# Recommendation model: table lookups, pairwise dot products, three-layer MLP

A Trainium2 kernel in raw Bass, and a series of changes to it. Each change is traced through the code, then its result is given.

The batch of 512 runs as four tiles of 128 samples. Six small tables stay in SBUF and are looked up by one-hot matmuls on three bf16 parts of each table; the other twenty are gathered by indirect DMA in five groups of four, transposed on the tensor engine by `turn` into `t_bank`, and copied into the double-buffered `xT` by the vector engine (even groups after tile 0) or the scalar engine (odd groups, and all groups of tile 0). For each tile `interact` forms every sample's 27 by 27 products in `prod`, the vector and scalar engines pick the 351 pairs, and `mlp` adds the pair products to the dense term in `bank[0]` and `bank[1]` and runs the remaining layers. The groups of the next tile, except groups 3 and 4 of the last tile, are turned at places of the current tile that the list `FILL` names, and all three engines follow that list. Every hand-over is ordered by a counted semaphore, such as `s_tr`, `s_pack`, `s_prod` and `s_l1`.

## The inputs

The reference program's inputs, by name, type and shape:

~~~text
r_dense_features: float32 [512, 128]
ids: int32 [512, 26]
tbl_0: float32 [12500, 128]
tbl_1: float32 [12500, 128]
tbl_2: float32 [1000, 128]
tbl_3: float32 [125000, 128]
tbl_4: float32 [1250, 128]
tbl_5: float32 [12500, 128]
tbl_6: float32 [1250, 128]
tbl_7: float32 [12500, 128]
tbl_8: float32 [1250, 128]
tbl_9: float32 [12500, 128]
tbl_10: float32 [1000, 128]
tbl_11: float32 [12500, 128]
tbl_12: float32 [1000, 128]
tbl_13: float32 [1000, 128]
tbl_14: float32 [1250, 128]
tbl_15: float32 [1000, 128]
tbl_16: float32 [1000, 128]
tbl_17: float32 [12500, 128]
tbl_18: float32 [1250, 128]
tbl_19: float32 [12500, 128]
tbl_20: float32 [1250, 128]
tbl_21: float32 [1250, 128]
tbl_22: float32 [1250, 128]
tbl_23: float32 [1250, 128]
tbl_24: float32 [1000, 128]
tbl_25: float32 [1000, 128]
W_top1: float32 [607, 512]
b_top1: float32 [512]
W_top2: float32 [512, 256]
b_top2: float32 [256]
W_top3: float32 [256, 1]
~~~

## The kernel

This version passes the check below.

~~~python
from contextlib import ExitStack
import numpy as np
import concourse.bass as bass
from concourse import mybir
F32 = mybir.dt.float32
F16 = mybir.dt.float16
BF16 = mybir.dt.bfloat16
I32 = mybir.dt.int32
ALU = mybir.AluOpType
ACT = mybir.ActivationFunctionType
P = 128
BATCH = 512
D = 128
TABLES = 26
SLOTS = TABLES + 1
SLOT_PITCH = 32
HID1, HID2 = 512, 256
TILES = BATCH // P
RESIDENT = 6
GATHERED = TABLES - RESIDENT
GROUP = 4
LOAD_GROUPS = [range(f, min(f + GROUP, GATHERED)) for f in range(0, GATHERED, GROUP)]
NG = len(LOAD_GROUPS)
ROWS_PER_PART = 8
MAX_RESIDENT_ROWS = 2048
KEPT = 3
QUADS = 4
MATMULS = P // QUADS
HALF = (SLOTS - 1) // 2
ROW_PITCH = 40
K_ROWS = 9
K_PAIRS = K_ROWS * HALF
K_TILES = SLOTS // K_ROWS
AFTER_DENSE, AFTER_PAIRS, AFTER_LAYER1, AFTER_LAYER2 = range(4)
FILL = [[[0], [1], [2], [3, 4]]] * (TILES - 2) + [[[0], [1], [2], []]]
LOOKUPS = [(0, 0, 4, 0), (1, 0, 4, 1), (2, 0, 4, 0), (3, 0, 3, 1), (4, 0, 3, 0), (5, 0, 2, 1),
           (5, 2, 3, 1), (3, 3, 4, 1), (4, 3, 4, 0), (5, 3, 4, 1)]
EARLY_GROUPS = {2: [0, 1, 2, 3], 3: [4]}
AT_END = {0: 6, 1: 7}
BEFORE_GROUP = {3: 8, 4: 9}
WARM_UP = 9
B1, B2, W3, ROW_ID = 0, HID1 // P, HID1 // P + HID2 // P, HID1 // P + 2 * (HID2 // P)
N_COLS = ROW_ID + ROWS_PER_PART
def build(nc, dense_t, ids, resident_ids, resident, gathered, w1_pairs, w1_dense, w2, columns, out):
    part_rows = resident[0].shape[0] // ROWS_PER_PART
    assert all(t.shape[0] == part_rows * ROWS_PER_PART <= MAX_RESIDENT_ROWS for t in resident)
    assert part_rows <= P
    with ExitStack() as ctx:
        def sb(name, shape, dt=F32):
            return ctx.enter_context(nc.sbuf_tensor(name, shape, dt))
        def sem(name):
            return ctx.enter_context(nc.semaphore(name))
        ids_sb = sb("ids_sb", [P, TILES, GATHERED], I32)
        emb = sb("emb", [P, 2, GATHERED, D])
        ident = sb("ident", [P, P])
        table = sb("table", [part_rows, RESIDENT, ROWS_PER_PART * D])
        rest = sb("rest", [part_rows, KEPT, ROWS_PER_PART * D])
        low = sb("low", [part_rows, KEPT, ROWS_PER_PART, D], BF16)
        ids_i = sb("ids_i", [part_rows, RESIDENT, BATCH], I32)
        ids_h = sb("ids_h", [part_rows, 2, BATCH], F16)
        mask = sb("mask", [part_rows, KEPT, ROWS_PER_PART, BATCH], BF16)
        known = sb("known", [D, 1 + RESIDENT, BATCH])
        xT = sb("xT", [D, 2, MATMULS, QUADS, SLOT_PITCH])
        inter_s = sb("inter_s", [P, SLOTS * (ROW_PITCH + 1) + 1])
        pairs_s = sb("pairs_s", [P, K_TILES, K_PAIRS])
        pairs = sb("pairs", [P, K_TILES, P])
        w1p_sb = sb("w1p_sb", [P, K_TILES, HID1])
        w1d_sb = sb("w1d_sb", [P, 2, HID1])
        w1_sum = sb("w1_sum", [P, HID1])
        w2_sb = sb("w2_sb", [P, HID1 // P, HID2])
        col_sb = sb("col_sb", [P, N_COLS])
        h1 = sb("h1", [P, HID1 // P, P])
        h2 = sb("h2", [P, HID2 // P, P])
        first = sb("first", [1, 2])
        y_row = sb("y_row", [1, BATCH])
        prod = ctx.enter_context(nc.psum_tensor("prod", [P, MATMULS, SLOT_PITCH], F32))
        half_bank = [prod[:, h * MATMULS // 2:(h + 1) * MATMULS // 2, :].rearrange("p j g -> p (j g)")
                     for h in range(2)]
        bank = [ctx.enter_context(nc.psum_tensor(f"bank{i}", [P, 512], F32)) for i in range(6)]
        t_bank = [bank[3], bank[4], bank[5], bank[0], bank[1]]
        pt_bank = [bank[2], half_bank[0], half_bank[1]]
        l1_bank = [bank[0], bank[1]]
        l2_bank = half_bank
        y_bank = bank[2]
        s_ids = sem("s_ids")
        s_idb = [sem(f"s_idb{r}") for r in range(RESIDENT)]
        s_table = [sem(f"s_table{r}") for r in range(RESIDENT)]
        s_dense = sem("s_dense")
        s_w1p = sem("s_w1p")
        s_w1d = sem("s_w1d")
        s_w2 = sem("s_w2")
        s_col = sem("s_col")
        s_gather = [[sem(f"s_gather{b}_{g}") for g in range(NG)] for b in range(2)]
        s_first = sem("s_first")
        s_zero = sem("s_zero")
        s_ident = sem("s_ident")
        s_pad = sem("s_pad")
        s_w1sum = sem("s_w1sum")
        s_idh = sem("s_idh")
        s_mask = sem("s_mask")
        s_rest = sem("s_rest")
        s_low = sem("s_low")
        s_look = sem("s_look")
        s_known = sem("s_known")
        s_tr = sem("s_tr")
        s_pack = [sem(f"s_pack{g}") for g in range(NG)]
        s_pack_end = sem("s_pack_end")
        s_pack_known = sem("s_pack_known")
        s_prod = sem("s_prod")
        s_blk = sem("s_blk")
        s_wrap = sem("s_wrap")
        s_pick_dve = sem("s_pick_dve")
        s_pick_act = sem("s_pick_act")
        s_ptr = sem("s_ptr")
        s_pair_dve = sem("s_pair_dve")
        s_pair_act = sem("s_pair_act")
        s_l1 = sem("s_l1")
        s_h1_act = sem("s_h1_act")
        s_h1_dve = sem("s_h1_dve")
        s_l2 = sem("s_l2")
        s_h2_act = sem("s_h2_act")
        s_h2_dve = sem("s_h2_dve")
        s_l3 = sem("s_l3")
        s_y = sem("s_y")
        s_out = sem("s_out")
        blocks = inter_s[:, 0:SLOTS * ROW_PITCH].rearrange("s (g f) -> s g f", f=ROW_PITCH)
        def upper_halves(words):
            return words.bitcast(BF16).rearrange("p (k d two) -> p k d two", k=ROWS_PER_PART, two=2)[:, :, :, 1]
        def by_row(words):
            return words.rearrange("p (k d) -> p k d", k=ROWS_PER_PART)
        def partners(k):
            first = (ROW_PITCH + 1) * K_ROWS * k + 1
            rows = inter_s[:, first:first + K_ROWS * (ROW_PITCH + 1)]
            return rows.rearrange("s (g f) -> s g f", g=K_ROWS)[:, :, 0:HALF]
        def picked(k):
            return pairs_s[:, k, :].rearrange("s (g f) -> s g f", g=K_ROWS)
        def slots(t, first, n):
            return xT[:, t % 2, :, :, first:first + n].rearrange("d j q f -> d q j f")
        def pack(t, g, half=None):
            n = len(LOAD_GROUPS[g])
            js = slice(0, MATMULS) if half is None else slice(half * MATMULS // 2, (half + 1) * MATMULS // 2)
            return (slots(t, 1 + RESIDENT + LOAD_GROUPS[g].start, n)[:, :, js, :],
                    t_bank[g][:, 0:n * P].rearrange("d (f q j) -> d q j f", f=n, q=QUADS)[:, :, js, :])
        def look_dst(n):
            _, first, end, b = LOOKUPS[n]
            return half_bank[b][:, 0:(end - first) * P]
        def lookups_for(t):
            return max(n + 1 for n, (_, first, end, _) in enumerate(LOOKUPS) if first <= t < end)
        def lookups_before(t):
            return RESIDENT + sum(t > u for u in AT_END) + (len(BEFORE_GROUP) if t == TILES - 1 else 0)
        block = ctx.enter_context(nc.Block())
        @block.sync
        def _(sp):
            sp.dma_start(ids_sb[:], ids.rearrange("(t s) f -> s t f", s=P)).then_inc(s_ids, 16)
            for r in range(RESIDENT):
                if r >= 1:
                    sp.dma_start(ids_i[:, r, :], resident_ids[r].partition_broadcast(part_rows)).then_inc(s_idb[r], 16)
                sp.dma_start(table[:, r, :], resident[r].rearrange("(p k) d -> p (k d)", k=ROWS_PER_PART)
                             ).then_inc(s_table[r], 16)
            sp.dma_start(known[:, 0, :], dense_t).then_inc(s_dense, 16)
            sp.dma_start(w1d_sb[:], w1_dense.rearrange("(c p) n -> p c n", p=P)).then_inc(s_w1d, 16)
            sp.dma_start(w1p_sb[0:K_PAIRS], w1_pairs.rearrange("(k p) n -> p k n", p=K_PAIRS)).then_inc(s_w1p, 16)
            sp.dma_start(w2_sb[:], w2.rearrange("(c p) n -> p c n", p=P)).then_inc(s_w2, 16)
            sp.wait_ge(s_y, TILES)
            sp.dma_start(out.rearrange("b o -> o b"), y_row[:]).then_inc(s_out, 16)
            sp.wait_ge(s_out, 16)
        @block.gpsimd
        def _(pool):
            nc.gpsimd.memset(ident[:], 0.0).then_inc(s_zero, 1)
            pool.wait_ge(s_zero, 1)
            nc.gpsimd.affine_select(out=ident[:], in_=ident[:], compare_op=ALU.not_equal, fill=1.0, base=0,
                                    pattern=[[-1, P]], channel_multiplier=1).then_inc(s_ident, 1)
            for b in range(2):
                nc.gpsimd.memset(xT[:, b, :, :, SLOTS:SLOT_PITCH], 0.0).then_inc(s_pad, 1)
            pool.wait_ge(s_ids, 16)
            for t in range(TILES):
                for g in range(NG):
                    if t >= 2:
                        pool.wait_ge(s_tr, NG * (t - 2) + g + 1)
                    for f in LOAD_GROUPS[g]:
                        nc.gpsimd.indirect_dma_start(
                            out=emb[:, t % 2, f, :], out_offset=None, in_=gathered[f],
                            in_offset=bass.IndirectOffsetOnAxis(ap=ids_sb[:, t, f:f + 1], axis=0),
                        ).then_inc(s_gather[t % 2][g], 16)
        @block.tensor
        def _(pe):
            def look_up(n):
                r, first, end, b = LOOKUPS[n]
                samples = slice(first * P, end * P)
                before = [m for m in range(n) if LOOKUPS[m][3] == b]
                if before:
                    pe.wait_ge(s_known, before[-1] + 1)
                pe.wait_ge(s_table[r], 16)
                for part in range(3):
                    if part == 1:
                        pe.wait_ge(s_rest, r + 1)
                    if part == 2:
                        pe.wait_ge(s_low, r + 1)
                    src = [upper_halves(table[:, r, :]), upper_halves(rest[:, r % KEPT, :]), low[:, r % KEPT]][part]
                    for k in range(ROWS_PER_PART):
                        if part == 0:
                            pe.wait_ge(s_mask, r * ROWS_PER_PART + k + 1)
                        mm = nc.tensor.matmul(look_dst(n), src[:, k, :], mask[:, r % KEPT, k, samples],
                                              start=(part == 0 and k == 0),
                                              stop=(part == 2 and k == ROWS_PER_PART - 1))
                mm.then_inc(s_look, 1)
            def turn(t, g):
                if t >= 1 and g in (3, 4):
                    pe.wait_ge((s_h1_act, s_h1_dve)[g - 3], t)
                pe.wait_ge(s_gather[t % 2][g], (t // 2 + 1) * 16 * len(LOAD_GROUPS[g]))
                for i, f in enumerate(LOAD_GROUPS[g]):
                    mm = nc.tensor.transpose(t_bank[g][:, i * P:(i + 1) * P],
                                             emb[:, t % 2, f, :], ident[:])
                mm.then_inc(s_tr, 1)
            def fill(t, place):
                for g in FILL[t][place] if t + 1 < TILES else ():
                    turn(t + 1, g)
            def interact(t):
                pe.wait_ge(s_pad, 2)
                pe.wait_ge(s_pack_known, t + 2)
                for g in range(NG):
                    pe.wait_ge(s_pack[g], t + 1)
                for i in range(MATMULS):
                    if i == MATMULS // 2:
                        pe.wait_ge(s_pack_end, t + 1)
                        pe.wait_ge(s_known, lookups_before(t))
                    for q in range(QUADS):
                        x = xT[:, t % 2, i, q, :]
                        mm = nc.tensor.matmul(prod[SLOT_PITCH * q:SLOT_PITCH * (q + 1), i, 0:SLOTS],
                                              x, x[:, 0:SLOTS], start=True, stop=True)
                mm.then_inc(s_prod, 1)
            def mlp(t):
                pe.wait_ge(s_w1sum, 1)
                pe.wait_ge(s_w1p, 16)
                def layer1(n, weights, x, last):
                    return nc.tensor.matmul(l1_bank[n // 2][:, (n % 2) * P:(n % 2 + 1) * P],
                                            weights[:, n * P:(n + 1) * P], x,
                                            start=(weights is w1_sum and n % 2 == 0), stop=last,
                                            skip_group_check=True)
                for n in range(HID1 // P):
                    layer1(n, w1_sum, known[:, 0, t * P:(t + 1) * P], False)
                fill(t, AFTER_DENSE)
                for k in range(K_TILES):
                    if k == K_TILES - 1:
                        pe.wait_ge(s_pick_dve, t + 1)
                    else:
                        pe.wait_ge(s_pick_act, t * 2 + k + 1)
                    if k == 0 and t >= 1:
                        pe.wait_ge(s_y, t)
                    nc.tensor.transpose(pt_bank[k][0:K_PAIRS, 0:P], pairs_s[:, k, :], ident[:]).then_inc(s_ptr, 1)
                    if k == 0:
                        fill(t, AFTER_PAIRS)
                pe.wait_ge(s_pair_act, t * 2 + 1)
                for n in range(HID1 // P):
                    layer1(n, w1p_sb[0:K_PAIRS, 0, :], pairs[0:K_PAIRS, 0, :], False)
                for n in range(HID1 // P):
                    for k in range(1, K_TILES):
                        if n == 0 and k == 1:
                            pe.wait_ge(s_pair_act, t * 2 + 2)
                        elif n == 0:
                            pe.wait_ge(s_pair_dve, t + 1)
                        mm = layer1(n, w1p_sb[0:K_PAIRS, k, :], pairs[0:K_PAIRS, k, :], k == K_TILES - 1)
                    if n % 2:
                        mm.then_inc(s_l1, 1)
                fill(t, AFTER_LAYER1)
                pe.wait_ge(s_w2, 16)
                for half in range(2):
                    pe.wait_ge((s_h1_act, s_h1_dve)[half], t + 1)
                    for m in range(HID2 // P):
                        for c in (2 * half, 2 * half + 1):
                            mm = nc.tensor.matmul(l2_bank[m][:, 0:P], w2_sb[:, c, m * P:(m + 1) * P], h1[:, c, :],
                                                  start=(c == 0), stop=(c == HID1 // P - 1))
                        if half == 1:
                            mm.then_inc(s_l2, 1)
                fill(t, AFTER_LAYER2)
                for m in range(HID2 // P):
                    pe.wait_ge((s_h2_act, s_h2_dve)[m], t + 1)
                    mm = nc.tensor.matmul(y_bank[0:1, 0:P], col_sb[:, W3 + m:W3 + m + 1], h2[:, m, :],
                                          start=(m == 0), stop=(m == HID2 // P - 1))
                mm.then_inc(s_l3, 1)
            pe.wait_ge(s_ident, 1)
            for _ in range(WARM_UP):
                nc.tensor.matmul(half_bank[1][:, 0:P], ident[:], ident[:], start=True, stop=True)
            for r in range(RESIDENT):
                look_up(r)
                for g in EARLY_GROUPS.get(r, ()):
                    turn(0, g)
            for t in range(TILES):
                interact(t)
                mlp(t)
                if t + 2 == TILES:
                    for g in range(3, NG):
                        look_up(BEFORE_GROUP[g])
                        turn(t + 1, g)
                elif t + 1 < TILES:
                    look_up(AT_END[t])
        @block.vector
        def _(dve):
            def pack_group(t, g):
                dve.wait_ge(s_tr, t * NG + g + 1)
                if t >= 2:
                    dve.wait_ge(s_prod, t - 1)
                if g < NG - 1:
                    nc.vector.tensor_copy(*pack(t, g)).then_inc(s_pack[g], 1)
                else:
                    nc.vector.tensor_copy(*pack(t, g, 0)).then_inc(s_pack[g], 1)
                    nc.vector.tensor_copy(*pack(t, g, 1)).then_inc(s_pack_end, 1)
            def fill(t, place):
                for g in FILL[t][place] if t + 1 < TILES else ():
                    if g % 2 == 0:
                        pack_group(t + 1, g)
            nc.vector.memset(first[:], 0.0).then_inc(s_first, 1)
            dve.wait_ge(s_col, 16)
            for r in range(RESIDENT):
                dve.wait_ge(s_idh, r + 1)
                if r >= KEPT:
                    dve.wait_ge(s_look, r - KEPT + 1)
                for k in range(ROWS_PER_PART):
                    nc.vector.tensor_scalar(mask[:, r % KEPT, k, :], ids_h[:, r % 2, :],
                                            col_sb[0:part_rows, ROW_ID + k:ROW_ID + k + 1], None,
                                            ALU.is_equal).then_inc(s_mask, 1)
                dve.wait_ge(s_table[r], 16)
                nc.vector.tensor_tensor(by_row(rest[:, r % KEPT, :]), by_row(table[:, r, :]),
                                        upper_halves(table[:, r, :]), ALU.subtract).then_inc(s_rest, 1)
                dve.wait_ge(s_rest, r + 1)
                nc.vector.tensor_tensor(low[:, r % KEPT], by_row(rest[:, r % KEPT, :]),
                                        upper_halves(rest[:, r % KEPT, :]), ALU.subtract).then_inc(s_low, 1)
            dve.wait_ge(s_w1d, 16)
            nc.vector.tensor_tensor(w1_sum[:], w1d_sb[:, 0, :], w1d_sb[:, 1, :], ALU.add).then_inc(s_w1sum, 1)
            for t in range(TILES):
                dve.wait_ge(s_prod, t + 1)
                if t >= 1:
                    dve.wait_ge(s_pick_act, t * 2)
                for rows in (slice(0, K_ROWS), slice(K_ROWS, SLOTS)):
                    nc.vector.transpose(blocks[:, rows, 0:MATMULS],
                                        prod[:, :, rows].rearrange("p j g -> p g j")).then_inc(s_blk, 1)
                dve.wait_ge(s_blk, 2 * t + 2)
                nc.vector.tensor_copy(blocks[:, SLOTS - HALF:SLOTS, SLOTS:SLOTS + HALF],
                                      blocks[:, SLOTS - HALF:SLOTS, 0:HALF]).then_inc(s_wrap, 1)
                dve.wait_ge(s_wrap, t + 1)
                nc.vector.tensor_copy(picked(2), partners(2)).then_inc(s_pick_dve, 1)
                fill(t, AFTER_DENSE)
                dve.wait_ge(s_ptr, t * K_TILES + 3)
                nc.vector.tensor_copy(pairs[0:K_PAIRS, 2, :], pt_bank[2][0:K_PAIRS, 0:P]).then_inc(s_pair_dve, 1)
                dve.wait_ge(s_l1, t * 2 + 2)
                for n in (2, 3):
                    last = nc.vector.tensor_scalar(h1[:, n, :], l1_bank[1][:, (n - 2) * P:(n - 1) * P],
                                                   col_sb[:, B1 + n:B1 + n + 1], 0.0, ALU.add, ALU.max)
                last.then_inc(s_h1_dve, 1)
                fill(t, AFTER_LAYER1)
                dve.wait_ge(s_l2, t * 2 + 2)
                nc.vector.tensor_scalar(h2[:, 1, :], l2_bank[1][:, 0:P], col_sb[:, B2 + 1:B2 + 2], 0.0,
                                        ALU.add, ALU.max).then_inc(s_h2_dve, 1)
                fill(t, AFTER_LAYER2)
                if t + 2 == TILES:
                    pack_group(t + 1, NG - 1)
        @block.scalar
        def _(act):
            def pack_group(t, g):
                act.wait_ge(s_tr, t * NG + g + 1)
                if t >= 2:
                    act.wait_ge(s_prod, t - 1)
                nc.scalar.copy(*pack(t, g)).then_inc(s_pack[g], 1)
            def fill(t, place):
                for g in FILL[t][place] if t + 1 < TILES else ():
                    if g % 2 == 1:
                        pack_group(t + 1, g)
            def pack_known(t, n):
                act.wait_ge(s_known, RESIDENT - 1 if t == 0 else lookups_for(t))
                if t >= 2:
                    act.wait_ge(s_prod, t - 1)
                nc.scalar.copy(slots(t, 0, n),
                               known[:, 0:n, t * P:(t + 1) * P].rearrange("d f (q j) -> d q j f", q=QUADS)
                               ).then_inc(s_pack_known, 1)
            def keep(n):
                r, first, end, _ = LOOKUPS[n]
                act.wait_ge(s_look, n + 1)
                nc.scalar.copy(known[:, 1 + r, first * P:end * P], look_dst(n)).then_inc(s_known, 1)
            act.dma_start(ids_i[:, 0, :], resident_ids[0].partition_broadcast(part_rows)).then_inc(s_idb[0], 16)
            act.dma_start(col_sb[:], columns).then_inc(s_col, 16)
            act.wait_ge(s_first, 1)
            nc.scalar.activation(first[0:1, 1:2], first[0:1, 0:1], ACT.Relu)
            for r in range(RESIDENT):
                act.wait_ge(s_idb[r], 16)
                if r >= 2:
                    act.wait_ge(s_mask, (r - 1) * ROWS_PER_PART)
                nc.scalar.copy(ids_h[:, r % 2, :], ids_i[:, r, :]).then_inc(s_idh, 1)
                if 2 <= r < RESIDENT - 1:
                    keep(r - 2)
            for r in range(RESIDENT - 3, RESIDENT - 1):
                for g in EARLY_GROUPS.get(r - 1, ()):
                    act.wait_ge(s_tr, g + 1)
                    nc.scalar.copy(*pack(0, g, 0 if g == NG - 1 else None)).then_inc(s_pack[g], 1)
                    if g == NG - 1:
                        nc.scalar.copy(*pack(0, g, 1)).then_inc(s_pack_end, 1)
                keep(r)
            act.wait_ge(s_dense, 16)
            pack_known(0, RESIDENT)
            act.wait_ge(s_look, RESIDENT)
            nc.scalar.copy(slots(0, RESIDENT, 1), look_dst(RESIDENT - 1)[:, 0:P].rearrange(
                "d (f q j) -> d q j f", f=1, q=QUADS)).then_inc(s_pack_known, 1)
            keep(RESIDENT - 1)
            for t in range(TILES):
                for k in (0, 1):
                    if k == 0:
                        act.wait_ge(s_blk, 2 * t + 1)
                    else:
                        act.wait_ge(s_wrap, t + 1)
                    nc.scalar.copy(picked(k), partners(k)).then_inc(s_pick_act, 1)
                    act.wait_ge(s_ptr, t * K_TILES + k + 1)
                    nc.scalar.copy(pairs[0:K_PAIRS, k, :], pt_bank[k][0:K_PAIRS, 0:P]).then_inc(s_pair_act, 1)
                fill(t, AFTER_PAIRS)
                act.wait_ge(s_l1, t * 2 + 1)
                for n in (0, 1):
                    last = nc.scalar.activation(h1[:, n, :], l1_bank[0][:, n * P:(n + 1) * P], ACT.Relu,
                                                bias=col_sb[:, B1 + n:B1 + n + 1])
                last.then_inc(s_h1_act, 1)
                if t + 2 < TILES:
                    pack_known(t + 1, 1 + RESIDENT)
                act.wait_ge(s_l2, t * 2 + 1)
                nc.scalar.activation(h2[:, 0, :], l2_bank[0][:, 0:P], ACT.Relu,
                                     bias=col_sb[:, B2:B2 + 1]).then_inc(s_h2_act, 1)
                fill(t, AFTER_LAYER2)
                act.wait_ge(s_l3, t + 1)
                nc.scalar.copy(y_row[0:1, t * P:(t + 1) * P], y_bank[0:1, 0:P]).then_inc(s_y, 1)
                if t + 2 == TILES:
                    keep(BEFORE_GROUP[3])
                    pack_group(t + 1, 3)
                    keep(BEFORE_GROUP[4])
                    pack_known(t + 1, 1 + RESIDENT)
                elif t + 1 < TILES:
                    keep(AT_END[t])
def kernel(**inputs):
    import concourse.bacc as bacc
    from concourse.bass_utils import run_bass_kernel_spmd
    tables = [np.asarray(inputs[f"tbl_{f}"]) for f in range(TABLES)]
    by_size = sorted(range(TABLES), key=lambda f: tables[f].shape[0])
    small = sorted(by_size[:RESIDENT])
    large = sorted(by_size[RESIDENT:])
    feature = [0] + [f + 1 for f in small + large]
    row_of = {}
    for a in range(SLOTS):
        for b in range(a + 1, SLOTS):
            row_of[a, b] = D + len(row_of)
    order = []
    for g in range(SLOTS):
        for k in range(1, HALF + 1):
            a, b = feature[g], feature[(g + k) % SLOTS]
            order.append(row_of[min(a, b), max(a, b)])
    w1 = np.asarray(inputs["W_top1"])
    last = w1.shape[0] - D
    ids = np.asarray(inputs["ids"])
    columns = [np.asarray(inputs[name]).reshape(-1, P).T for name in ("b_top1", "b_top2", "W_top3")]
    row_id = np.arange(P * ROWS_PER_PART, dtype=np.float32).reshape(P, ROWS_PER_PART)
    arrays = {
        "dense_t": np.asarray(inputs["r_dense_features"]).T,
        "ids": ids[:, large],
        "resident_ids": ids[:, small].T,
        **{f"tbl_{f}": tables[f] for f in range(TABLES)},
        "w1_pairs": w1[order],
        "w1_dense": np.concatenate([w1[:D], w1[last:]]),
        "w2": inputs["W_top2"],
        "columns": np.concatenate(columns + [row_id], axis=1),
    }
    nc = bacc.Bacc("TRN2", target_bir_lowering=False, num_devices=1)
    sent, aps = {}, {}
    for name, a in arrays.items():
        a = np.ascontiguousarray(a)
        sent[f"in_{name}"] = a
        aps[name] = nc.dram_tensor(f"in_{name}", a.shape, mybir.dt.from_np(a.dtype), kind="ExternalInput").ap()
    out = nc.dram_tensor("out_y", (BATCH, 1), F32, kind="ExternalOutput").ap()
    build(nc, aps["dense_t"], aps["ids"], aps["resident_ids"], [aps[f"tbl_{f}"] for f in small],
          [aps[f"tbl_{f}"] for f in large], aps["w1_pairs"], aps["w1_dense"], aps["w2"], aps["columns"], out)
    r = run_bass_kernel_spmd(nc, [sent], core_ids=[0])
    return r.results[0]["out_y"]
~~~

## The check

Each version is built for the chip and then run in the instruction-level simulator with its race detector on. The run must end, and the outputs must be finite and agree with the reference within bounds. A version can fail by a data race (a PSUM bank conflict among them), a semaphore race, a deadlock, NaN or inf, wrong values, a read of memory that it has not written, or a refusal by the build. The simulator fills memory that was never written with NaN and refuses most reads of bytes that still belong to an earlier tile.

## Change 1, to the kernel above

~~~diff
--- before.py
+++ after.py
@@ -31,8 +31,9 @@
 K_ROWS = 9
 K_PAIRS = K_ROWS * HALF
 K_TILES = SLOTS // K_ROWS
-AFTER_DENSE, AFTER_PAIRS, AFTER_LAYER1, AFTER_LAYER2 = range(4)
-FILL = [[[0], [1], [2], [3, 4]]] * (TILES - 2) + [[[0], [1], [2], []]]
+AMONG_PRODUCTS, AFTER_DENSE, AFTER_PAIRS, AFTER_LAYER1, AFTER_LAYER2 = range(5)
+BETWEEN = [8, 17, 25]
+FILL = [[[0], [1], [], [2], [3, 4]]] * (TILES - 2) + [[[], [0], [1], [2], []]]
 LOOKUPS = [(0, 0, 4, 0), (1, 0, 4, 1), (2, 0, 4, 0), (3, 0, 3, 1), (4, 0, 3, 0), (5, 0, 2, 1),
            (5, 2, 3, 1), (3, 3, 4, 1), (4, 3, 4, 0), (5, 3, 4, 1)]
 EARLY_GROUPS = {2: [0, 1, 2, 3], 3: [4]}
@@ -215,6 +216,18 @@
             def fill(t, place):
                 for g in FILL[t][place] if t + 1 < TILES else ():
                     turn(t + 1, g)
+            def layer1(n, weights, x, last):
+                return nc.tensor.matmul(l1_bank[n // 2][:, (n % 2) * P:(n % 2 + 1) * P],
+                                        weights[:, n * P:(n + 1) * P], x,
+                                        start=(weights is w1_sum and n % 2 == 0), stop=last,
+                                        skip_group_check=True)
+            def between(t, place):
+                if place == 1:
+                    fill(t, AMONG_PRODUCTS)
+                pe.wait_ge(s_w1sum, 1)
+                for n in range(HID1 // P):
+                    if n // 2 == place // 2 and place != 1:
+                        layer1(n, w1_sum, known[:, 0, t * P:(t + 1) * P], False)
             def interact(t):
                 pe.wait_ge(s_pad, 2)
                 pe.wait_ge(s_pack_known, t + 2)
@@ -224,21 +237,15 @@
                     if i == MATMULS // 2:
                         pe.wait_ge(s_pack_end, t + 1)
                         pe.wait_ge(s_known, lookups_before(t))
+                    if i in BETWEEN:
+                        between(t, BETWEEN.index(i))
                     for q in range(QUADS):
                         x = xT[:, t % 2, i, q, :]
                         mm = nc.tensor.matmul(prod[SLOT_PITCH * q:SLOT_PITCH * (q + 1), i, 0:SLOTS],
                                               x, x[:, 0:SLOTS], start=True, stop=True)
                 mm.then_inc(s_prod, 1)
             def mlp(t):
-                pe.wait_ge(s_w1sum, 1)
                 pe.wait_ge(s_w1p, 16)
-                def layer1(n, weights, x, last):
-                    return nc.tensor.matmul(l1_bank[n // 2][:, (n % 2) * P:(n % 2 + 1) * P],
-                                            weights[:, n * P:(n + 1) * P], x,
-                                            start=(weights is w1_sum and n % 2 == 0), stop=last,
-                                            skip_group_check=True)
-                for n in range(HID1 // P):
-                    layer1(n, w1_sum, known[:, 0, t * P:(t + 1) * P], False)
                 fill(t, AFTER_DENSE)
                 for k in range(K_TILES):
                     if k == K_TILES - 1:
@@ -328,6 +335,7 @@
             dve.wait_ge(s_w1d, 16)
             nc.vector.tensor_tensor(w1_sum[:], w1d_sb[:, 0, :], w1d_sb[:, 1, :], ALU.add).then_inc(s_w1sum, 1)
             for t in range(TILES):
+                fill(t, AMONG_PRODUCTS)
                 dve.wait_ge(s_prod, t + 1)
                 if t >= 1:
                     dve.wait_ge(s_pick_act, t * 2)
@@ -401,6 +409,7 @@
                 "d (f q j) -> d q j f", f=1, q=QUADS)).then_inc(s_pack_known, 1)
             keep(RESIDENT - 1)
             for t in range(TILES):
+                fill(t, AFTER_DENSE)
                 for k in (0, 1):
                     if k == 0:
                         act.wait_ge(s_blk, 2 * t + 1)
~~~

The change moves the `w1_sum` products from `mlp` into the `interact` loop at the steps in `BETWEEN`, and moves earlier the turns of some groups of the next tile. Two things are to be checked: whether `bank[0]` and `bank[1]` have been emptied by `pack` before `layer1` writes them, and whether every group in the new `FILL` is packed exactly once by its engine without a circular wait.

`t_bank` places group 3 in `bank[0]` and group 4 in `bank[1]`, which are also `l1_bank`. `between` writes `n` 0 and 1 into `bank[0]` at `i` = 8, and `n` 2 and 3 into `bank[1]` at `i` = 25. Before its loop `interact` waits `pe.wait_ge(s_pack[g], t + 1)` for all five groups, which covers the whole copy out of `bank[0]`. Group 4 leaves in two halves; the second raises `s_pack_end`, awaited at `i` = 16. Both banks are emptied first.

For `t` 0 and 1 the vector engine's calls meet groups 0, 2 and 4, and the scalar engine's calls meet 1 and 3. For `t` = 2 they meet 0 and 2, and 1; the `t + 2 == TILES` branches pack 3 and 4. Each group is packed once.

The vector engine's opening wait, `s_tr` at 5(t+1)+1, is raised at `i` = 17; up to there the tensor engine needs only counts raised at the start or in earlier tiles, `s_w1sum`, raised before the vector engine's tile loop, and the gather, which waits for no turn later than `turn(t - 1, 0)`. The scalar engine's, 5(t+1)+2, is raised right after the products, behind `s_w1p` and the gather. No circle forms.

Verdict: it passes the check.

Result: the version passed the check.

## Change 2, on top of change 1

~~~diff
--- before.py
+++ after.py
@@ -245,7 +245,15 @@
                                               x, x[:, 0:SLOTS], start=True, stop=True)
                 mm.then_inc(s_prod, 1)
             def mlp(t):
+                pe.wait_ge(s_w1sum, 1)
                 pe.wait_ge(s_w1p, 16)
+                def layer1(n, weights, x, last):
+                    return nc.tensor.matmul(l1_bank[n // 2][:, (n % 2) * P:(n % 2 + 1) * P],
+                                            weights[:, n * P:(n + 1) * P], x,
+                                            start=(weights is w1_sum and n % 2 == 0), stop=last,
+                                            skip_group_check=True)
+                for n in range(HID1 // P):
+                    layer1(n, w1_sum, known[:, 0, t * P:(t + 1) * P], False)
                 fill(t, AFTER_DENSE)
                 for k in range(K_TILES):
                     if k == K_TILES - 1:
~~~

The change puts the wait on `s_w1sum`, a local `layer1` and the four `w1_sum` products back at the start of `mlp`, while those in `between` stay. Two things are to be checked: whether each `l1_bank` column holds the dense term exactly once when the pair products are added, and whether no engine still needs other contents of `bank[0]` and `bank[1]` at that point.

By the start of `mlp`, `between` has left dense terms of `n` 0 and 1 in `bank[0]` and of `n` 2 and 3 in `bank[1]`. The repeated products carry `start=(weights is w1_sum and n % 2 == 0)`, true for `n` 0 and 2. The Trainium skill's PSUM page states that such a matmul clears the written-bits, not the data, of its whole 2 KiB bank on the quadrants it writes, here all four, and overwrites its own columns. `n` = 0 therefore replaces columns 0 to 127; `n` = 1, without `start`, finds clear bits at 128 to 255 and overwrites too. `n` 2 and 3 do the same in `bank[1]`. The three pair products of each `n` then add to one dense term.

The readers of these banks for this tile wait for `s_l1` at 2t+1 and 2t+2, raised only by the last pair products of `n` 1 and 3. The copies of groups 3 and 4 were awaited through `s_pack[3]` and `s_pack_end`. `turn(t + 1, 0)` writes `bank[3]`. No engine needs what is overwritten.

Verdict: it passes the check.

Result: the version passed the check.

## Change 3, on top of change 1

~~~diff
--- before.py
+++ after.py
@@ -226,7 +226,7 @@
                     fill(t, AMONG_PRODUCTS)
                 pe.wait_ge(s_w1sum, 1)
                 for n in range(HID1 // P):
-                    if n // 2 == place // 2 and place != 1:
+                    if n % 2 == place // 2 and place != 1:
                         layer1(n, w1_sum, known[:, 0, t * P:(t + 1) * P], False)
             def interact(t):
                 pe.wait_ge(s_pad, 2)
~~~

The change selects the `w1_sum` products in `between` by `n % 2` in place of `n // 2`, so `n` 0 and 2 run at the first place and 1 and 3 at the last. Two things are to be checked: whether in each `l1_bank` the `start` product precedes the other column's product, and whether `pack(t, NG - 1, 1)` has finished reading `bank[1]` before `layer1` writes there.

`n % 2 == place // 2` gives `n` 0 and 2 at `i` = 8 and `n` 1 and 3 at `i` = 25. The two `start` products are `n` 0 and 2, one per bank, and the Trainium skill's PSUM page has matmuls start and complete in program order. Between the two places come only products into `prod` and, for `t` 0 and 1, `turn(t + 1, 0)` into `bank[3]`. The `start` product precedes the other column in both banks.

`bank[1]` is `t_bank[4]`. For tile 1 the vector engine copies it twice: `pack(t, g, 0)` raises `s_pack[4]`, then `pack(t, g, 1)` raises `s_pack_end`. Before its loop the tensor engine waits for `s_pack[4]` at 2, the first copy only; `pe.wait_ge(s_pack_end, t + 1)` stands at `i` = 16. At `i` = 8 `n` = 2 writes columns 0 to 127 of `bank[1]`, and no wait passed by then is raised by the second copy or anything behind it.

That copy reads the same bank on all 128 partitions, including half of those columns. The write and the read are unordered: a data race, and on a chip a bank collision.

Verdict: it fails with a data race.

Result: the version failed with a data race.

~~~text
PsumBankConflict: PSUM bank conflict (core 0): PE WRITE(bank1) and the earlier DVE READ(bank1) both use PSUM bank 3, partitions 0-31, and nothing orders them: the earlier instruction is DVE instruction #74 and engine PE is only synchronized with DVE instructions through #73. Two engines may not access one 2048-byte PSUM bank within the same 32-partition quadrant at the same time, reads included and whether or not their bytes overlap (here partitions 0-127 on DVE and 0-127 on PE): the bank is one single-ported RAM per partition and the hardware does not arbitrate. On trn2 the NEFF runs to completion and NRT reports TRAINIUM_NC_ERROR_TYPE_PSUM_COLLISION (NRT_EXEC_COMPLETED_WITH_ERR, code 1004), a colliding read can return corrupted data and a colliding Activation or DVE write is mostly dropped; measured for every pairing of a PE write, an Activation read or write and a DVE read or write in one block, clean across quadrants and across banks. Order the two with a semaphore wait, or put them on different banks. (neuron-cc's scheduler fences such pairs, in a pass concourse does not run; Tile serializes the accesses to each PSUM bank.)
[cut]
~~~

## Change 4, on top of change 1

~~~diff
--- before.py
+++ after.py
@@ -335,7 +335,6 @@
             dve.wait_ge(s_w1d, 16)
             nc.vector.tensor_tensor(w1_sum[:], w1d_sb[:, 0, :], w1d_sb[:, 1, :], ALU.add).then_inc(s_w1sum, 1)
             for t in range(TILES):
-                fill(t, AMONG_PRODUCTS)
                 dve.wait_ge(s_prod, t + 1)
                 if t >= 1:
                     dve.wait_ge(s_pick_act, t * 2)
~~~

The change removes the call `fill(t, AMONG_PRODUCTS)` from the start of the vector engine's tile loop. Two things are to be checked: whether `s_pack[0]` still reaches `t + 1` for every tile on which `interact` waits, and whether `t_bank[0]` is copied into `xT` before the tensor engine's `turn` next writes that bank.

`FILL[0]` and `FILL[1]` list group 0 only under `AMONG_PRODUCTS`. The vector engine's remaining `fill` calls meet groups 2 and 4 there, and the scalar engine's `fill` takes odd groups only. `s_pack[0]` thus gets 1 from tile 0's early copy and nothing for tile 1, while `interact(1)` waits for 2. The next increment is `pack_group(3, 0)`, which the vector engine meets in its pass `t` = 2.

`t_bank[0]` is `bank[3]`. `turn(1, 0)` fills it at `i` = 17 of `interact(0)`, and no engine copies it, so slots 7 to 10 of tile 1's half of `xT` stay unwritten. The next `turn` into the bank, and the products that would read those slots, stand behind that same wait, so the wait is met first.

The circle is short. The tensor engine stands before the products of `interact(1)`, needing `s_pack[0]` at 2. The vector engine, done with tile 0, opens tile 1 with `dve.wait_ge(s_prod, t + 1)`, needing 2 and seeing 1; the second increment belongs to the last product of `interact(1)`. Neither moves.

Verdict: it deadlocks.

Result: the version deadlocked.

~~~text
DeadlockException: Deadlock detected!
simulate(): machine quiescent with 5 timeline(s) still parked — deadlock:
  Core 0: PE waits for DVE, DVE waits for PE.
  Core 0: PE is stuck at I-831 (EventSemaphore, just before kernel.py:244): s_pack0 (Sem140) is 1 and must be >= 2. DVE I-1672 (TensorCopy, kernel.py:311) would add 1, but comes 20 instructions after I-1641, where DVE is stuck.
  Core 0: DVE is stuck at I-1641 (EventSemaphore, just before kernel.py:342): s_prod (Sem147) is 1 and must be >= 2. PE I-974 (Matmult, kernel.py:244) would add 1, but comes 138 instructions after I-831, where PE is stuck; 2 more instructions would add to it.
[cut]
~~~

## Change 5, on top of change 1

~~~diff
--- before.py
+++ after.py
@@ -409,7 +409,6 @@
                 "d (f q j) -> d q j f", f=1, q=QUADS)).then_inc(s_pack_known, 1)
             keep(RESIDENT - 1)
             for t in range(TILES):
-                fill(t, AFTER_DENSE)
                 for k in (0, 1):
                     if k == 0:
                         act.wait_ge(s_blk, 2 * t + 1)
~~~

The change removes the call `fill(t, AFTER_DENSE)` from the start of the scalar engine's tile loop. Two things are to be checked: whether each odd group that `FILL` lists under `AFTER_DENSE` is still copied from its `t_bank` into `xT`, and whether `s_pack[1]` reaches the count that `interact` waits for on every tile.

`FILL[0]` and `FILL[1]` list group 1 under `AFTER_DENSE`, and `FILL[2]` lists group 0 there. The vector engine calls `fill` at that place but takes even groups only. The scalar engine's remaining calls, `AFTER_PAIRS` and `AFTER_LAYER2`, meet only group 3 for these two passes. Group 1 of tiles 1 and 2 is never copied out of `bank[4]`, so tile 1's slots 11 to 14 in `xT` stay unwritten.

`s_pack[1]` stands at 1 from tile 0's early copy; `interact(1)` waits for 2 before any product, so that wait is met before the unwritten slots are read. The only later increment is `pack_group(3, 1)`, in the scalar engine's pass `t` = 2.

In pass `t` = 1 the scalar engine first waits for `s_blk` at 3, with 2 raised by tile 0. The third comes from the vector engine's transpose, which stands behind its opening `fill(t, AMONG_PRODUCTS)`: `pack_group(2, 0)` needs `s_tr` at 11, and two tiles of five turns have given 10. The eleventh is `turn(2, 0)` at `i` = 17 of `interact(1)`, behind the tensor engine's wait. The circle of three closes.

Verdict: it deadlocks.

Result: the version deadlocked.

~~~text
DeadlockException: Deadlock detected!
simulate(): machine quiescent with 11 timeline(s) still parked — deadlock:
  Core 0: ACT waits for DVE, DVE waits for PE, PE waits for ACT.
  Core 0: ACT is stuck at I-1779 (TensorCopy, kernel.py:417): s_blk (Sem148) is 2 and must be >= 3. DVE I-1647 (StreamTranspose, kernel.py:343) would add 1, but comes 3 instructions after I-1643, where DVE is stuck; 5 more instructions would add to it.
  Core 0: DVE is stuck at I-1643 (EventSemaphore, just before kernel.py:311): s_tr (Sem139) is 10 and must be >= 11. PE I-910 (Matmult, kernel.py:213) would add 1, but comes 76 instructions after I-831, where PE is stuck; 9 more instructions would add to it.
[cut]
~~~
